# A change to a kernel

A Trainium2 kernel in raw Bass. Each change is traced through the code before it is run; then its result is given, and at the end why.

## The inputs

From the reference program:

~~~python
kernel_name = 'mk_seq_preln_d2_jaxref_r8_64d589'
~~~

The reference program's inputs, by name, type and shape:

~~~text
L0_attn_x: float32 [4, 1024, 128]
L0_attn_q_heads: float32 [128, 128]
L0_attn_k_heads: float32 [128, 128]
L0_attn_v_heads: float32 [128, 128]
L0_attn_output_proj: float32 [128, 128]
L0_ffn_Wfc_s: float32 [128, 512]
L0_ffn_bfc_s: float32 [512]
L0_ffn_Wproj_s: float32 [512, 128]
L0_ffn_bproj_s: float32 [128]
L0_ffn_Wr: float32 [128, 8]
L0_ffn_Wfc: float32 [8, 128, 512]
L0_ffn_bfc: float32 [8, 512]
L0_ffn_Wproj: float32 [8, 512, 128]
L0_ffn_bproj: float32 [8, 128]
L1_attn_Wq: float32 [128, 16, 64]
L1_attn_Wkv_down: float32 [128, 32]
L1_attn_Wk_up: float32 [32, 16, 64]
L1_attn_Wv_up: float32 [32, 16, 64]
L1_attn_Wout: float32 [16, 64, 128]
L1_ffn_gate_w: float32 [16, 128]
L1_ffn_expert_bias: float32 [16]
L1_ffn_w_gate: float32 [16, 128, 128]
L1_ffn_w_up: float32 [16, 128, 128]
L1_ffn_w_down: float32 [16, 128, 128]
L1_ffn_shared_gate_w: float32 [128, 128]
L1_ffn_shared_up_w: float32 [128, 128]
L1_ffn_shared_down_w: float32 [128, 128]
~~~

## The kernel

This version passes the check below. Parts that the changes do not touch are left out, as marked.

~~~python
from contextlib import ExitStack
import concourse.bass as bass
from concourse import mybir
F32 = mybir.dt.float32
F32R = mybir.dt.float32r
BF16 = mybir.dt.bfloat16
ALU = mybir.AluOpType
ACT = mybir.ActivationFunctionType
AXX = mybir.AxisListType.X
P = 128
D = 128
BATCH, SEQ = 4, 1024
TOK = BATCH * SEQ
TILES = TOK // P
ST = 512
NST = TOK // ST
TPS = ST // P
TPB = SEQ // P
HEADS = 16
EPS = 1e-5
MASKED = -1e30
ROUTE_SCALE = 2.826
def lin(g, a, c):
    u, par = g
    return u * (2 * a) + (par * a + c)
# ... lines 26 to 28 left out
        yield u
def wait_past(eng, sem, value):
    if not isinstance(value, int) or value > 0:
        eng.wait_ge(sem, value)
class Shared:
    def __init__(self, nc, ctx):
# ... lines 35 to 41 stand in the diff
    def sem(self, name):
        return self.ctx.enter_context(self.nc.semaphore(name))
def causal_pieces():
    full, partial = [], []
    for j in range(TPB):
        for half in range(SEQ // ST):
# ... lines 48 to 60 stand in the diff
    nc, sem = k.nc, k.sem
    stats_done, combined, std_ready = sem(name + "_stats"), sem(name + "_comb"), sem(name + "_std")
    x_loaded = sem(name + "_xld")
    st = k.stats
    with nc.Block() as block:
        if load is not None:
# ... lines 67 to 104 left out
        last = nc_ts(k, xn[:, t, :], tile)
    last.then_inc(ready, 1)
def nc_ts(k, out, tile):
    one = bass.ds(tile, 1)
    return k.nc.vector.tensor_scalar(out, k.x[:, one, :].rearrange("p o d -> p (o d)"), k.mean[:, one], k.rstd[:, one],
                                     ALU.subtract, ALU.mult)
def project_0(k, w_q, w_k, w_v, scr_q, scr_k, scr_v):
    nc, sem = k.nc, k.sem
    VW = 9
    with ExitStack() as c:
        sb = lambda n, s, d: c.enter_context(nc.sbuf_tensor(n, s, d))
        pb = lambda n: c.enter_context(nc.psum_tensor(n, [P, ST], F32))
# ... lines 117 to 129 left out
        with nc.Block() as block:
            @block.sync
            def _(sp):
                for dst, src in ((wq, w_q), (wk, w_k), (wv, w_v)):
                    sp.dma_start(dst[:, :], src).then_inc(loaded, 16)
                for u in rounds(sp, NST // 2):
                    for par in range(2):
                        g = (u, par)
                        cols = slice(par * ST, (par + 1) * ST)
# ... lines 139 to 169 left out
            def _(act):
                act.wait_ge(ones, 2)
                for u in rounds(act, NST // 2):
                    for par in range(2):
                        g = (u, par)
                        act.wait_ge(xT_done, lin(g, 1, 1))
                        nc.scalar.copy(xnT[par][:, :], xT_ps[par][:, :]).then_inc(xnT_ready, 1)
                        wait_past(act, stored[par], 16 * NSTORE * u)
                        for n, done in enumerate((q_done, k_done)):
                            act.wait_ge(done, lin(g, 1, 1))
                            nc.scalar.copy(hi[par][n][:, :], qk_ps[par][n][:, :]).then_inc(hi_ready, 1)
                        act.wait_ge(v_done, lin(g, 1, 1))
                        nc.scalar.copy(v1[par][:, :, :, 0:VW - 1],
                                       v_ps[par][:, :].rearrange("p (t h c) -> p t h c", t=TPS, h=HEADS)).then_inc(v_ready, 1)
            @block.tensor
            def _(pe):
                pe.wait_ge(loaded, 48)
                for u in rounds(pe, NST // 2):
                    for par in range(2):
                        g = (u, par)
                        pe.wait_ge(xn_ready, lin(g, 1, 1))
                        for t in range(TPS):
                            last = nc.tensor.transpose(xT_ps[par][:, t * P:(t + 1) * P], xn[par][:, t, :], k.ident[:, :])
# ... lines 193 to 202 left out
def attention(k, name, HG, R, VD, scale, load_q, load_k, load_v, shared_k, out):
    nc, sem = k.nc, k.sem
    NG = BATCH * HEADS // HG
    CT = P // HG
    VW = VD + 1
    MROW = 96
    KH = 1 if shared_k else HG
    KI = (lambda h: 0) if shared_k else (lambda h: h)
# ... lines 211 to 230 stand in the diff
        qS = [sb(f"qS{i}", [P, HG, SEQ], F32R) for i in range(2)]
        kS = [sb(f"kS{i}", [P, KH, SEQ], F32R) for i in range(2)]
# ... lines 233 to 246 stand in the diff
        init, one_set, unit_ready, red_done, mcopy_done, out_done = (
            sem(name + n) for n in ("init", "one", "unit", "red", "mc", "out"))
        st_ready, exp_done, masked, pv_done, o_copied, rec_done = (
            sem(name + n) for n in ("st", "exp", "mask", "pv", "oc", "rec"))
        ldS = [sem(name + f"ldS{i}") for i in range(2)]
        ldT = [sem(name + f"ldT{i}") for i in range(2)]
        row_set = [[sem(name + f"row{i}{h}") for h in range(HG)] for i in range(2)]
        def after(g, n):
            u, par = g
            return (u + (par + n) // 2, (par + n) % 2)
        def at(g, step):
            return isinstance(g[0], int) and lin(g, 1, 0) == step
        def unit_base(g):
            return NU + LEAD if at(g, 0) else lin(g, NU + 1, NU - 1 + (0 if at(g, NG - 1) else LEAD))
        def unit_slot(g):
            return (LEAD + (g[1] if at(g, 0) else g[1] + 1)) % 2
        def units_of(g):
            if at(g, NG - 1):
                return [("o", 0, 0, -1)]
            if at(g, NG - 2):
                return own[:OUT_AT] + [("o", 0, 0, -1)] + own[OUT_AT:]
            return base_units if at(g, 0) else with_out
        def before(g):
            units = start_units if at(g, 0) else own if at(g, NG - 1) else base_units
            shift = 0 if at(g, 0) else -1
            return [(x[0], x[1], x[2], x[3] + shift) for x in units[-2:]]
        def beside(units, slot):
            return range(min(slot, len(units)), min(slot + 1, len(units)) if slot < NSLOT - 1 else len(units))
        def main_steps(eng, step):
            step((0, 0))
            step((0, 1))
            with eng.Fori(1, NG // 2 - 1) as u:
                step((u, 0))
                step((u, 1))
            step((NG // 2 - 1, 0))
            step((NG // 2 - 1, 1))
        END = (NG // 2 - 1, 1)
        with nc.Block() as block:
            @block.sync
            def _(sp):
# ... lines 287 to 290 left out
                def load_T(g):
                    load_q(sp, qT[g[1]], g, ldT[g[1]])
                    load_k(sp, kT[g[1]], g, ldT[g[1]])
                    load_v(sp, vst[g[1]], g, ldT[g[1]])
                def set_row(g, h):
                    sp.wait_ge(mcopy_done, lin(g, HG, h + 1))
                    sp.dma_start(qT[g[1]][MROW:MROW + 1, h, :].bitcast(F32),
                                 mrow[g[1]][:, h, :].bitcast(F32)).then_inc(row_set[g[1]][h], 16)
                def step(g):
                    if not at(g, 0) and not at(g, NG - 1):
                        sp.wait_ge(pv_done, lin(g, NP, 0))
                        load_T(after(g, 1))
                    if not at(g, NG - 2) and not at(g, NG - 1):
                        sp.wait_ge(red_done, lin(g, TPB * HG, TPB * HG))
                        load_S(after(g, 2))
                    if not at(g, NG - 1):
                        for h in range(HG):
                            set_row(after(g, 1), h)
# ... lines 309 to 312 left out
                for h in range(HG):
# ... lines 314 to 316 left out
            def _(pool):
                for t in (*qS, *kS, *qT, *kT):
                    nc.gpsimd.memset(t[:, :, :].bitcast(F32), 0.0).then_inc(init, 1)
                def step(g):
                    for p in range(NP):
                        if not DIAGONALS[p]:
                            continue
# ... lines 324 to 330 stand in the diff
            @block.vector
            def _(dve):
                nc.vector.memset(one[0:1, :], 1.0).then_inc(one_set, 1)
                nc.vector.memset(zero[:, :], 0.0).then_inc(one_set, 1)
                dve.wait_ge(one_set, 2)
                dve.wait_ge(init, 2 * 4)
                for t in kT:
                    for h in range(KH):
                        nc.vector.tensor_copy(t[MROW:MROW + 1, h, :], one[0:1, :]).then_inc(one_set, 1)
                def consume(units, base, slot, g):
                    for n, (kind, h, i, ahead) in enumerate(units):
                        if kind == "m":
                            continue
                        _, par = after(g, ahead)
                        dve.wait_ge(unit_ready, base + (n + 1))
                        buf = s_ps[(slot + n) % 2]
                        if kind == "S":
                            nc.vector.tensor_reduce(mneg[par][:, h, i:i + 1], buf[:, 0:(i + 1) * P], AXX, ALU.max,
                                                    negate=True).then_inc(red_done, 1)
                        else:
                            gO = after(g, ahead)
                            o = buf[:, :].rearrange("p (i h c) -> p i h c", i=TPB, h=HG)
                            nc.vector.reciprocal(rec[par][:, :, :], o[:, :, :, VD]).then_inc(rec_done, 1)
                            dve.wait_ge(rec_done, lin(gO, 1, 1))
                            nc.vector.tensor_tensor(
                                out[:, bass.ds(lin(gO, 1, 0), 1), :, :].rearrange("p o i (h c) -> p (o i) h c", h=HG),
                                o[:, :, :, 0:VD], rec[par][:, :, :].unsqueeze(3).broadcast_to([P, TPB, HG, VD]),
                                ALU.mult).then_inc(out_done, 1)
                consume(start_units, 0, 0, (0, 0))
                main_steps(dve, lambda g: consume(units_of(g), unit_base(g), unit_slot(g), g))
# ... lines 361 to 366 stand in the diff
                for n, (kind, h, _, ahead) in enumerate(start_units):
                    if kind == "m":
                        copy_max(0, 0, n, (0, 0), h)
                def step(g):
                    units = units_of(g)
                    for p in range(NP):
# ... lines 373 to 381 stand in the diff
                                if kind == "m":
                                    gm = after(g, ahead)
# ... lines 384 to 392 stand in the diff
                for b in range(SEQ // ST):
                    nc.tensor.matmul(o_ps[:, b * ST:(b + 1) * ST], zero[:, 0:P], zero[:, :], start=True, stop=True)
                def unit(units, last_units, base, slot, n, g):
                    kind, h, i, ahead = units[n]
                    gU = after(g, ahead)
                    prev = units[n - 2] if n >= 2 else last_units[n] if last_units else None
                    if prev is not None:
                        gP = after(g, prev[3])
                        if prev[0] == "S":
                            pe.wait_ge(red_done, lin(gP, TPB * HG, S_ORDER[prev[:3]] + 1))
                        elif prev[0] == "m":
                            pe.wait_ge(mcopy_done, lin(gP, HG, prev[1] + 1))
                        else:
# ... lines 406 to 412 stand in the diff
                        for c0 in range(0, w, ST):
                            c1 = min(c0 + ST, w)
# ... lines 415 to 448 stand in the diff
                    for p in range(NP):
                        for h in range(HG):
                            slot = p * HG + h
                            if p == 0:
                                pe.wait_ge(row_set[g[1]][h], g[0] * 16 + 16)
                            if not (at(g, 0) and slot < 2):
                                pe.wait_ge(exp_done, lin(g, NSLOT, slot - 1))
                            off = 0
                            for j, q0, q1 in PIECES[p]:
                                last = nc.tensor.matmul(t_ps[slot % 2][:, off:off + q1 - q0],
                                                        kT[g[1]][0:MROW + 1, KI(h), j * P:(j + 1) * P],
                                                        qT[g[1]][0:MROW + 1, h, q0:q1], start=True, stop=True)
                                off += q1 - q0
# ... lines 462 to 471 stand in the diff
    GW = attn.shape[3]
    NC = NHG * GW // P
    with ExitStack() as c:
        sb = lambda n, s, d: c.enter_context(nc.sbuf_tensor(name + n, s, d))
        w = w_out
        stage = [sb(f"st{i}", [P, TPS, NHG * GW], F32) for i in range(2)]
        aT = [sb(f"aT{i}", [P, NC, ST], F32) for i in range(2)]
        aT_ps = [c.enter_context(nc.psum_tensor(name + f"aps{i}", [P, ST], F32)) for i in range(4)]
        y_ps = [c.enter_context(nc.psum_tensor(name + f"y{i}", [P, ST], F32)) for i in range(2)]
        staged, turned, aT_ready, y_ready, added = (sem(name + n) for n in ("sg", "tr", "aT", "y", "add"))
        with nc.Block() as block:
# ... lines 483 to 493 left out
            def _(pe):
                for u in rounds(pe, NST // 2):
                    for par in range(2):
                        g = (u, par)
                        pe.wait_ge(staged, lin(g, TPS, TPS))
                        for n in range(NC):
# ... lines 500 to 504 left out
                            for t in range(TPS):
                                last = nc.tensor.transpose(aT_ps[m][:, t * P:(t + 1) * P], stage[par][:, t, n * P:(n + 1) * P],
                                                           k.ident[:, :])
# ... lines 508 to 516 left out
            def _(act):
                for u in rounds(act, NST // 2):
                    for par in range(2):
                        g = (u, par)
                        wait_past(act, y_ready, u * 2)
                        for n in range(NC):
                            act.wait_ge(turned, lin(g, NC, n + 1))
                            nc.scalar.copy(aT[par][:, n, :], aT_ps[(par * NC + n) % 4][:, :]).then_inc(aT_ready, 1)
# ... lines 525 to 533 left out
def route(k, name, E, K, w_router, bias_row, xnT, gateT):
# ... lines 535 to 538 left out
    with ExitStack() as c:
        sb = lambda n, s, d: c.enter_context(nc.sbuf_tensor(name + n, s, d))
        pb = lambda n: c.enter_context(nc.psum_tensor(name + n, [P, ST], F32))
# ... lines 542 to 548 left out
        sel = [sb(f"sel{i}", [P, TPS, E], F32) for i in range(2)]
# ... lines 550 to 559 left out
        l_done, lg_ready, pr_ready, chain, g_done, g_kept, gt_ready = (
            sem(name + n) for n in ("l", "lg", "pr", "ch", "gd", "gk", "gt"))
        with nc.Block() as block:
# ... lines 563 to 590 left out
            def _(act):
                for u in rounds(act, NST // 2):
                    for par in range(2):
# ... lines 594 to 596 left out
                        nc.scalar.copy(xs[par][:, :], xT_ps[par][:, :]).then_inc(xs_ready, 1)
# ... lines 598 to 603 left out
                        nc.scalar.copy(gateT[:, bass.ds(lin(g, ST, 0), ST)], g_ps[par][0:2 * E, :]).then_inc(g_kept, 1)
# ... lines 605 to 615 left out
            def _(dve):
# ... lines 617 to 620 left out
                def steps(u, par, per):
                    g = (u, par)
                    def link(ins):
                        count[0] += 1
                        ins.then_inc(chain, 1)
                        dve.wait_ge(chain, u * per + count[0])
# ... lines 627 to 634 left out
                    if K == 2:
# ... lines 636 to 639 left out
                        for t in range(TPS):
                            n = nc.vector.max(srt[par][:, t, :], pr[par][:, t, 0:E])
                            n.then_inc(chain, 1)
                        count[0] += TPS
                        dve.wait_ge(chain, u * per + count[0])
                        link(nc.vector.tensor_copy(top[par][:, :, 0:K], srt[par][:, :, 0:K]))
                        values, chosen = pr[par], p
                    else:
# ... lines 648 to 653 left out
                        for t in range(TPS):
                            nc.vector.max(top[par][:, t, :], sel[par][:, t, :]).then_inc(chain, 1)
                        count[0] += TPS
                        dve.wait_ge(chain, u * per + count[0])
                        values, chosen = sel[par], sel[par][:, :, :]
                    hold()
                    for t in range(TPS):
                        nc.vector.match_replace(rep[par][:, t, :], top[par][:, t, :], values[:, t, :], TAKEN).then_inc(chain, 1)
                    count[0] += TPS
                    dve.wait_ge(chain, u * per + count[0])
# ... lines 664 to 680 left out
                assert count[0] == per, (count[0], per)
def moe_0(k, w_fc, b_fc, w_proj, b_proj, b_proj_s, xnT, gateT, sel):
    nc, sem = k.nc, k.sem
    E, NCH = 8, 4
    NE = E + 1
    NH = NE * NCH
    with ExitStack() as c:
        sb = lambda n, s, d: c.enter_context(nc.sbuf_tensor("m0_" + n, s, d))
        pb = lambda n: c.enter_context(nc.psum_tensor("m0_" + n, [P, ST], F32))
        wfc, wpr = sb("wfc", [P, NE, NCH * P], F32), sb("wpr", [P, NE, NCH, D], F32)
        bfc, bps = sb("bfc", [P, NH], F32), sb("bps", [P, 1], F32)
        bp = sb("bp", [2 * E, D], F32)
        bph, bpl = sb("bph", [2 * E, D], F32R), sb("bpl", [2 * E, D], F32R)
# ... lines 694 to 699 left out
        b_ps, t_ps = pb("b"), pb("t")
        loaded, split, fc_done, h_ready, y_done = (sem("m0_" + n) for n in ("ld", "sp", "fc", "h", "y"))
        gb_done, gb_ready, summed, turned, added = (sem("m0_" + n) for n in ("gd", "gb", "sum", "tr", "add"))
        NDVE = 1 + 2 * E
        with nc.Block() as block:
            @block.sync
            def _(sp):
                for dst, src in ((bfc[:, :], b_fc), (bps[:, :], b_proj_s), (bp[0:E, :], b_proj), (bp[E:2 * E, :], b_proj)):
# ... lines 708 to 712 left out
            def _(pe):
                pe.wait_ge(loaded, 16 * (4 + 2 * NE))
                pe.wait_ge(split, 2)
                def supertile(g, u, par):
                    cols = bass.ds(lin(g, ST, 0), ST)
                    def project(n):
# ... lines 719 to 724 left out
                        if ch == NCH - 1:
                            if e == 0:
                                nc.tensor.matmul(y_ps[0][:, :], bph[:, :], gateT[:, cols], start=False, stop=False)
                                last = nc.tensor.matmul(y_ps[0][:, :], bpl[:, :], gateT[:, cols], start=False, stop=True)
                            last.then_inc(y_done, 1)
                    for n in range(NH):
                        e, ch = divmod(n, NCH)
                        wait_past(pe, h_ready, lin(g, NH, max(n - 2, 0)))
                        if ch == 0 and e:
                            wait_past(pe, gb_ready, lin(g, E, e - 1))
# ... lines 735 to 741 stand in the diff
                    project(NH - 1)
                    pe.wait_ge(summed, lin(g, NDVE, NDVE))
                    wait_past(pe, added, lin(g, 1, 0))
                    for t in range(TPS):
                        last = nc.tensor.transpose(t_ps[:, t * P:(t + 1) * P], acc[par][:, t * P:(t + 1) * P], k.ident[:, :])
# ... lines 747 to 751 left out
            def _(act):
                act.wait_ge(loaded, 16 * (4 + 2 * NE))
                for u in rounds(act, NST // 2):
                    for par in range(2):
                        g = (u, par)
                        for n in range(NH):
# ... lines 758 to 761 left out
                            if ch == 0 and e:
                                wait_past(act, gb_done, lin(g, E, e))
                                wait_past(act, summed, lin(g, NDVE, 2 * (e - 2) if e >= 3 else 0))
                                nc.scalar.copy(gb[e % 2][:, :], b_ps[:, :]).then_inc(gb_ready, 1)
            @block.vector
            def _(dve):
# ... lines 768 to 771 left out
                def supertile(g, par):
# ... lines 773 to 783 left out
                    for e in range(1, NE):
                        dve.wait_ge(y_done, lin(g, NE, e + 1))
                        wait_past(dve, gb_ready, lin(g, E, e))
# ... lines 787 to 792 left out
                    nc.vector.tensor_tensor(rows, t_ps[:, :].rearrange("p (t d) -> p t d", t=TPS), rows, ALU.add)\
# ... lines 794 to 802 left out
        sb = lambda n, s: c.enter_context(nc.sbuf_tensor("ab_" + n, s, F32))
# ... lines 804 to 830 left out
def project_1(k, a_q, w_kv, scr_q, scr_k, scr_v):
# ... lines 832 to 834 left out
    NT = NC + 1
    with ExitStack() as c:
        sb = lambda n, s, d: c.enter_context(nc.sbuf_tensor("p1_" + n, s, d))
        pb = lambda n: c.enter_context(nc.psum_tensor("p1_" + n, [P, ST], F32))
# ... lines 839 to 845 left out
        t_ps = [pb(f"t{i}") for i in range(NT)]
# ... lines 847 to 852 left out
        with nc.Block() as block:
            @block.sync
            def _(sp):
                sp.dma_start(wkv[:, :], w_kv).then_inc(loaded, 16)
                for u in rounds(sp, NST // 2):
                    for par in range(2):
                        g = (u, par)
                        cols = slice(par * ST, (par + 1) * ST)
# ... lines 861 to 888 left out
            def _(act):
                act.wait_ge(ones, 2)
                for u in rounds(act, NST // 2):
                    for par in range(2):
                        g = (u, par)
                        act.wait_ge(xT_done, lin(g, 1, 1))
                        nc.scalar.copy(xnT[par][:, :], xT_ps[par][:, :]).then_inc(xnT_ready, 1)
                        wait_past(act, stored[par], u * (16 * NSTORE))
                        for n in range(NT):
                            act.wait_ge(t_done, lin(g, NT, n + 1))
                            nc.scalar.copy(hi[par][0:rows[n], n, :], t_ps[n][0:rows[n], :]).then_inc(hi_ready, 1)
# ... lines 900 to 903 left out
            def _(pe):
                pe.wait_ge(loaded, 16)
                for u in rounds(pe, NST // 2):
                    for par in range(2):
                        g = (u, par)
                        pe.wait_ge(xn_ready, lin(g, 1, 1))
                        for t in range(TPS):
                            last = nc.tensor.transpose(xT_ps[par][:, t * P:(t + 1) * P], xn[par][:, t, :], k.ident[:, :])
                        last.then_inc(xT_done, 1)
                        pe.wait_ge(xnT_ready, lin(g, 1, 1))
                        for n in range(NT):
                            wait_past(pe, lo_ready, lin(g, NT, 0) if n == NT - 1 else lin(g, NT, 0))
                            w = a_q[:, n * P:(n + 1) * P] if n < NC else wkv[:, :]
                            nc.tensor.matmul(t_ps[n][0:rows[n], :], w, xnT[par][:, :], start=True, stop=True).then_inc(t_done, 1)
# ... lines 918 to 922 left out
def moe_1(k, w_g, w_u, w_d, xnT, gateT, sel, out):
    nc, sem = k.nc, k.sem
    E = 16
    NE = E + 1
    with ExitStack() as c:
        sb = lambda n, s, d: c.enter_context(nc.sbuf_tensor("m1_" + n, s, d))
        pb = lambda n: c.enter_context(nc.psum_tensor("m1_" + n, [P, ST], F32))
# ... lines 930 to 937 left out
        b_ps, y_ps, t_ps = pb("b"), pb("y"), pb("t")
        loaded, g_done, u_done, gb_done, gb_ready, silu_ready, prod_ready, h_ready = (
            sem("m1_" + n) for n in ("ld", "g", "u", "gd", "gb", "si", "pr", "h"))
        y_done, y_kept, turned, added, stored = (sem("m1_" + n) for n in ("yd", "yk", "tr", "add", "st"))
        with nc.Block() as block:
# ... lines 943 to 953 left out
            def _(pe):
                pe.wait_ge(loaded, 48)
                def supertile(g, par):
                    cols = bass.ds(lin(g, ST, 0), ST)
# ... lines 958 to 964 left out
                    for e in range(NE):
                        wait_past(pe, silu_ready, lin(g, NE, max(e - 1, 0)))
                        nc.tensor.matmul(g_ps[e % 2][:, :], wg[:, e, :], xnT[:, cols], start=True, stop=True).then_inc(g_done, 1)
                        wait_past(pe, h_ready, lin(g, NE, max(e - 1, 0)))
                        if e < E:
# ... lines 970 to 976 stand in the diff
                    pe.wait_ge(y_kept, lin(g, 1, 1))
                    wait_past(pe, added, lin(g, 1, 0))
                    for t in range(TPS):
                        last = nc.tensor.transpose(t_ps[:, t * P:(t + 1) * P], y[par][:, t * P:(t + 1) * P], k.ident[:, :])
                    last.then_inc(turned, 1)
# ... lines 982 to 985 left out
            def _(act):
                for u in rounds(act, NST // 2):
                    for par in range(2):
                        g = (u, par)
                        for e in range(NE):
# ... lines 991 to 993 left out
                            if e < E:
                                act.wait_ge(gb_done, lin(g, E, e + 1))
                                wait_past(act, h_ready, lin(g, NE, max(e - 1, 0)))
                                nc.scalar.copy(gb[e % 2][:, :], b_ps[:, :]).then_inc(gb_ready, 1)
                        act.wait_ge(y_done, lin(g, 1, 1))
                        wait_past(act, turned, u * 2)
                        nc.scalar.copy(y[par][:, :], y_ps[:, :]).then_inc(y_kept, 1)
            @block.vector
            def _(dve):
                for u in rounds(dve, NST // 2):
                    for par in range(2):
                        g = (u, par)
                        for e in range(NE):
                            gated = e < E
# ... lines 1008 to 1013 left out
                            if gated:
                                dve.wait_ge(gb_ready, lin(g, E, e + 1))
# ... lines 1016 to 1018 left out
                                nc.vector.sem_inc(h_ready, 1)
                        dve.wait_ge(turned, lin(g, 1, 1))
                        rows = k.x[:, bass.ds(lin(g, TPS, 0), TPS), :]
                        nc.vector.tensor_tensor(rows, t_ps[:, :].rearrange("p (t d) -> p t d", t=TPS), rows, ALU.add)\
                            .then_inc(added, 1)
def constants(k, sel0, sel1):
# ... lines 1025 to 1061 stand in the diff
    v0 = scr("scr_v0", [BATCH, 4, P, TPB, 36])
    q1, k1 = scr("scr_q1", [2, BATCH, 512, SEQ]), scr("scr_k1", [2, BATCH, 32, SEQ])
    v1 = scr("scr_v1", [BATCH, P, TPB, 33])
    def split_rows(scr, HG, R, parts):
        def load(sp, tile, g, s):
            for n, part in enumerate(parts):
                src = scr[part].rearrange("b c n -> (b c) n")[bass.ds(lin(g, HG * R, 0), HG * R), :]
                sp.dma_start(tile[n * R:(n + 1) * R, :, :].bitcast(F32), src.rearrange("(h r) n -> r h n", h=HG)).then_inc(s, 16)
# ... lines 1070 to 1075 left out
    def load_k1(sp, tile, g, s):
        for n, part in enumerate((0, 1, 0)):
            src = k1[part, bass.ds(batch_of(g), 1), :, :].rearrange("b c n -> (b c) n")
# ... lines 1079 to 1081 left out
        sp.dma_start(tile[:, :, 0, :], src).then_inc(s, 16)
    def load_x(sp, loaded):
        xt = a["L0_attn_x"].rearrange("(t p) d -> p t d", p=P)
        for half in range(2):
            rows = slice(half * TILES // 2, (half + 1) * TILES // 2)
            sp.dma_start(k.x[:, rows, :], xt[:, rows, :]).then_inc(loaded, 16)
# ... lines 1088 to 1094 stand in the diff
        with ExitStack() as c:
            attn = sb(c, "attn0", [P, 16, TPB, 32])
            attention(k, "a0", 4, 8, 8, 8.0 ** -0.5, split_rows(q0, 4, 8, (0, 0, 1)), split_rows(k0, 4, 8, (0, 1, 0)),
                      load_v0, False, attn)
            w_o = sb(c, "w_o", [P, 1, D])
# ... lines 1100 to 1102 left out
        with ExitStack() as c:
            xnT, gateT = sb(c, "xnT0", [P, TOK]), sb(c, "gateT0", [16, TOK], F32R)
            route(k, "r0", 8, 2, a["L0_ffn_Wr"], None, xnT, gateT)
            moe_0(k, a["Wfc"], a["bfc"], a["Wproj"], a["L0_ffn_bproj"], a["L0_ffn_bproj_s"], xnT, gateT, sel0)
        ln_stats(k, "ln2")
        with ExitStack() as c:
            a_v = sb(c, "a_v", [P, 4, D])
            with ExitStack() as c1:
                a_q = sb(c1, "a_q", [P, 512])
                absorb(k, a["L1_attn_Wq"], a["L1_attn_Wk_up"], a["L1_attn_Wv_up"], a["L1_attn_Wout"], a_q, a_v)
                project_1(k, a_q, a["L1_attn_Wkv_down"], q1, k1, v1)
            attn = sb(c, "attn1", [P, 32, TPB, 64])
            attention(k, "a1", 2, 32, 32, 64.0 ** -0.5, split_rows(q1, 2, 32, (0, 0, 1)), load_k1, load_v1, True, attn)
            project_out(k, "o1", attn, a_v, 8)
        ln_stats(k, "ln3")
        with ExitStack() as c:
            xnT, gateT = sb(c, "xnT1", [P, TOK]), sb(c, "gateT1", [32, TOK], F32R)
            route(k, "r1", 16, 8, a["L1_ffn_gate_w"], a["L1_ffn_expert_bias"], xnT, gateT)
            moe_1(k, a["w_gate"], a["w_up"], a["w_down"], xnT, gateT, sel1, out)
# ... lines 1122 to 1128 left out
def kernel(**inputs):
# ... lines 1130 to 1152 left out
    aps = {n: nc.dram_tensor(n, v.shape, mybir.dt.from_np(v.dtype), kind="ExternalInput").ap() for n, v in arrays.items()}
# ... lines 1154 to 1157 left out
~~~

## The check

Each version is built for the chip and then run in the instruction-level simulator with its race detector on. The run must end, and the outputs must be finite and agree with the reference within bounds. A version can fail by a data race, a semaphore race, a deadlock, NaN or inf, wrong values, a read of memory that it has not written, or a refusal by the build. The simulator fills memory that was never written with NaN and refuses most reads of bytes that still belong to an earlier tile.

## Change 1, to the kernel above

~~~diff
--- before.py
+++ after.py
@@ -35,7 +35,7 @@
         self.nc, self.ctx = nc, ctx
         sb = lambda n, s, d: ctx.enter_context(nc.sbuf_tensor(n, s, d))
         self.ident, self.ident_bf = sb("ident", [P, P], F32), sb("ident_bf", [P, P], BF16)
-        self.mask_q, self.mask_k = sb("mask_q", [P, P], BF16), sb("mask_k", [P, P], BF16)
+        self.mask_q = sb("mask_q", [P, P], BF16)
         self.x = sb("x", [P, TILES, D], F32)
         self.stats = sb("stats", [P, TILES, 6], F32)
         self.mean, self.rstd, self.tmp = (sb(n, [P, TILES], F32) for n in ("mean", "rstd", "dev"))
@@ -48,13 +48,18 @@
             q0, q1 = max(j * P, half * ST), (half + 1) * ST
             if q0 < q1:
                 (full if q1 - q0 == ST else partial).append((j, q0, q1))
-    pieces = [[seg] for seg in full]
+    pairs = []
     while partial:
         seg = partial.pop(0)
         mate = next(s for s in partial if s[2] - s[1] + seg[2] - seg[1] == ST)
         partial.remove(mate)
-        pieces.append([seg, mate])
-    return pieces
+        pairs.append([seg, mate])
+    plain = [[seg] for seg in full if seg[0] * P != seg[1]]
+    first, last = [[seg] for seg in full if seg[0] * P == seg[1]]
+    pieces = [first]
+    for pair in pairs:
+        pieces += [plain.pop(0), pair]
+    return pieces + [last] + plain
 PIECES = causal_pieces()
 NP = len(PIECES)
 def ln_stats(k, name, load=None):
@@ -211,20 +216,41 @@
     NSLOT = NP * HG
     NLOAD = 6
     LEAD = 6
+    BLOCKS = [b for pair in zip(reversed(range(TPB // 2, TPB)), range(TPB // 2)) for b in pair]
+    PBUF = 3
+    assert NP % PBUF == 0
     DIAGONALS = [[(off, seg) for off, seg in zip((0, p[0][2] - p[0][1]), p) if seg[1] == seg[0] * P] for p in PIECES]
     NDIAG = [sum(1 + len(d) for d in DIAGONALS[:p + 1] if d) for p in range(NP)]
     PER_MASK = NDIAG[-1]
     chain = []
     for h in range(HG):
-        blocks = [("S", h, i) for i in reversed(range(TPB))]
-        chain += blocks[:1] + ([("m", h - 1, 0)] if h else []) + blocks[1:]
+        blocks = [("S", h, i) for i in BLOCKS]
+        chain += blocks[:2] + ([("m", h - 1, 0)] if h else []) + blocks[2:]
     chain.append(("m", HG - 1, 0))
     S_ORDER = {u: n for n, u in enumerate(x for x in chain if x[0] == "S")}
     NU = len(chain)
     start_units = [(*x, 0) for x in chain] + [(*x, 1) for x in chain[:LEAD]]
     own = [(*x, 1) for x in chain[LEAD:]]
     base_units = own + [(*x, 2) for x in chain[:LEAD]]
-    OUT_AT = 4
+    DELAY = HG // 2
+    VALUES, CARRIED = ({s: [] for s in range(NSLOT)} for _ in range(2))
+    for p in range(NP):
+        for part in range(2):
+            s = p * HG + HG - 1 + DELAY + part * (HG // 2)
+            (VALUES[s] if s < NSLOT else CARRIED[s - NSLOT]).append((p, part))
+    parts = {}
+    for p, piece in enumerate(PIECES):
+        off = 0
+        for seg in piece:
+            for part in range(2):
+                c0, c1 = max(off, part * (ST // 2)), min(off + seg[2] - seg[1], (part + 1) * (ST // 2))
+                if c0 < c1:
+                    parts.setdefault((p, part), []).append((seg, c0, seg[1] + c0 - off, seg[1] + c1 - off))
+            off += seg[2] - seg[1]
+    LAST_OF_BANK = [max(p for p, piece in enumerate(PIECES) if any(s[1] // ST == b for s in piece)) for b in range(2)]
+    COPY_0 = next(s for s in VALUES if (LAST_OF_BANK[0], 1) in VALUES[s]) + 1
+    COPY_1 = max(s for s in CARRIED if CARRIED[s]) + 1
+    OUT_AT = COPY_1 + 2
     with_out = base_units[:OUT_AT] + [("o", 0, 0, -1)] + base_units[OUT_AT:]
     with ExitStack() as c:
         sb = lambda n, s, d: c.enter_context(nc.sbuf_tensor(name + n, s, d))
@@ -233,14 +259,14 @@
         qT = [sb(f"qT{i}", [P, HG, SEQ], F32R) for i in range(2)]
         kT = [sb(f"kT{i}", [P, KH, SEQ], F32R) for i in range(2)]
         vst = [sb(f"v{i}", [P, TPB, KH, VW], F32) for i in range(2)]
-        prob = [sb(f"p{i}", [P, HG, ST], F32) for i in range(2)]
+        prob = [sb(f"p{i}", [P, HG, ST], F32) for i in range(PBUF)]
         mneg = [sb(f"m{i}", [P, HG, TPB], F32) for i in range(2)]
         mrow = [sb(f"mr{i}", [TPB, HG, P], F32R) for i in range(2)]
-        osb = [sb(f"o{i}", [P, SEQ], F32) for i in range(2)]
+        osb = sb("o", [P, SEQ], F32)
         rec = [sb(f"rec{i}", [P, TPB, HG], F32) for i in range(2)]
         zero = sb("zero", [P, ST], BF16)
         held = sb("held", [P, NP], F32)
-        one = osb[0]
+        one = osb
         s_ps = [c.enter_context(nc.psum_tensor(name + f"S{i}", [P, SEQ], F32)) for i in range(2)]
         t_ps = [c.enter_context(nc.psum_tensor(name + f"T{i}", [P, ST], F32)) for i in range(2)]
         o_ps = c.enter_context(nc.psum_tensor(name + "O", [P, SEQ], F32))
@@ -324,7 +350,7 @@
                         pool.wait_ge(exp_done, lin(g, NSLOT, (p + 1) * HG))
                         nc.gpsimd.tensor_tensor(held[:, p:p + 1], k.ident[:, 0:1], k.ident[:, 0:1], ALU.add).then_inc(masked, 1)
                         for off, _ in DIAGONALS[p]:
-                            block_ = prob[(g[1] + p) % 2][:, :, off:off + P]
+                            block_ = prob[p % PBUF][:, :, off:off + P]
                             nc.gpsimd.affine_select(out=block_, in_=block_, compare_op=ALU.is_ge, fill=0.0, base=0,
                                                     pattern=[[0, HG], [1, P]], channel_multiplier=-1).then_inc(masked, 1)
                 main_steps(pool, step)
@@ -361,6 +387,12 @@
                 consume([("o", 0, 0, 0)], unit_base(END) + 1, unit_slot(END) + 1, END)
             @block.scalar
             def _(act):
+                def copy_out(g, bank):
+                    act.wait_ge(pv_done, lin(g, NP, LAST_OF_BANK[bank] + 1))
+                    if bank == 0 and not at(g, 0):
+                        act.wait_ge(out_done, lin(g, 1, 0))
+                    cols = slice(bank * ST, (bank + 1) * ST)
+                    nc.scalar.copy(osb[:, cols], o_ps[:, cols]).then_inc(o_copied, 1)
                 def copy_max(base, slot, n, g, h):
                     act.wait_ge(unit_ready, base + (n + 1))
                     nc.scalar.copy(mrow[g[1]][:, h, :], s_ps[(slot + n) % 2][0:TPB, 0:P]).then_inc(mcopy_done, 1)
@@ -373,9 +405,9 @@
                         for h in range(HG):
                             slot = p * HG + h
                             act.wait_ge(st_ready, lin(g, NSLOT, slot + 1))
-                            if h == 0 and not (at(g, 0) and p < 2):
-                                act.wait_ge(pv_done, lin(g, NP, p - 1))
-                            nc.scalar.activation(prob[(g[1] + p) % 2][:, h, :], t_ps[slot % 2][:, :], ACT.Exp, scale=scale)\
+                            if h == 0 and not (at(g, 0) and p < PBUF):
+                                act.wait_ge(pv_done, lin(g, NP, p - PBUF + 1))
+                            nc.scalar.activation(prob[p % PBUF][:, h, :], t_ps[slot % 2][:, :], ACT.Exp, scale=scale)\
                                 .then_inc(exp_done, 1)
                             for n in beside(units, slot):
                                 kind, hm, _, ahead = units[n]
@@ -384,9 +416,12 @@
                                     if not at(gm, 1):
                                         act.wait_ge(row_set[gm[1]][hm], gm[0] * 16)
                                     copy_max(unit_base(g), unit_slot(g), n, gm, hm)
-                    act.wait_ge(pv_done, lin(g, NP, NP))
-                    nc.scalar.copy(osb[g[1]][:, :], o_ps[:, :]).then_inc(o_copied, 1)
+                            if slot == COPY_0:
+                                copy_out(g, 0)
+                            if slot == COPY_1 and not at(g, 0):
+                                copy_out(after(g, -1), 1)
                 main_steps(act, step)
+                copy_out(END, 1)
             @block.tensor
             def _(pe):
                 pe.wait_ge(one_set, 2 + 2 * KH)
@@ -406,7 +441,7 @@
                             pe.wait_ge(out_done, lin(gP, 1, 1))
                     buf = s_ps[(slot + n) % 2]
                     if kind == "S":
-                        if (h, i) == (0, TPB - 1):
+                        if (h, i) == (0, BLOCKS[0]):
                             pe.wait_ge(ldS[gU[1]], gU[0] * (16 * NLOAD) + 16 * NLOAD)
                         w = (i + 1) * P
                         q = qS[gU[1]][0:MROW, h, i * P:(i + 1) * P]
@@ -415,34 +450,34 @@
                             nc.tensor.matmul(buf[:, c0:c1], q, kS[gU[1]][0:MROW, KI(h), c0:c1], start=True, stop=c1 < w)
                         last = nc.tensor.matmul(buf[:, i * P:w], k.ident_bf[:, :], k.mask_q[:, :], start=False, stop=True)
                     elif kind == "m":
-                        pe.wait_ge(red_done, lin(gU, TPB * HG, S_ORDER[("S", h, 0)] + 1))
+                        pe.wait_ge(red_done, lin(gU, TPB * HG, S_ORDER[("S", h, BLOCKS[-1])] + 1))
                         last = nc.tensor.transpose(buf[0:TPB, 0:P], mneg[gU[1]][:, h, :], k.ident[:, :])
                     else:
-                        pe.wait_ge(o_copied, lin(gU, 1, 1))
+                        pe.wait_ge(o_copied, lin(gU, 2, 2))
                         for b in range(TPB):
-                            last = nc.tensor.transpose(buf[:, b * P:(b + 1) * P], osb[gU[1]][:, b * P:(b + 1) * P], k.ident[:, :])
+                            last = nc.tensor.transpose(buf[:, b * P:(b + 1) * P], osb[:, b * P:(b + 1) * P], k.ident[:, :])
                     last.then_inc(unit_ready, 1)
                 for n in range(len(start_units)):
                     unit(start_units, None, 0, 0, n, (0, 0))
-                order = [seg for piece in PIECES for seg in piece]
-                opens = {b: next(s for s in order if s[1] // ST == b) for b in range(SEQ // ST)}
-                closes = {b: [s for s in order if s[1] // ST == b][-1] for b in range(SEQ // ST)}
-                def values(g, p):
-                    if DIAGONALS[p]:
+                order = [(p, part, *x) for p in range(NP) for part in range(2) for x in parts[p, part]]
+                opens = {b: next(x for x in order if x[2][1] // ST == b) for b in range(SEQ // ST)}
+                closes = {b: [x for x in order if x[2][1] // ST == b][-1] for b in range(SEQ // ST)}
+                def values(g, p, part):
+                    if part == 0 and DIAGONALS[p]:
                         pe.wait_ge(masked, lin(g, PER_MASK, NDIAG[p]))
-                    else:
+                    elif part == 0:
                         pe.wait_ge(exp_done, lin(g, NSLOT, (p + 1) * HG))
-                    if p == 0 and not at(g, 0):
-                        pe.wait_ge(o_copied, lin(g, 1, 0))
-                    off = 0
-                    for seg in PIECES[p]:
-                        j, q0, q1 = seg
+                    if part == 0 and p < SEQ // ST and not at(g, 0):
+                        pe.wait_ge(o_copied, lin(g, 2, p - 1))
+                    for x in parts[p, part]:
+                        seg, off, q0, q1 = x
+                        bank = q0 // ST
                         for h in range(HG):
-                            last = nc.tensor.matmul(o_ps[h * CT:h * CT + VW, q0:q1], vst[g[1]][:, j, KI(h), :],
-                                                    prob[(g[1] + p) % 2][:, h, off:off + q1 - q0],
-                                                    start=opens[q0 // ST] == seg, stop=closes[q0 // ST] == seg)
-                        off += q1 - q0
-                    last.then_inc(pv_done, 1)
+                            last = nc.tensor.matmul(o_ps[h * CT:h * CT + VW, q0:q1], vst[g[1]][:, seg[0], KI(h), :],
+                                                    prob[p % PBUF][:, h, off:off + q1 - q0],
+                                                    start=opens[bank] == (p, part, *x), stop=closes[bank] == (p, part, *x))
+                    if part == 1:
+                        last.then_inc(pv_done, 1)
                 def step(g):
                     units = units_of(g)
                     pe.wait_ge(ldT[g[1]], g[0] * (16 * (NLOAD + 1)) + 16 * (NLOAD + 1))
@@ -462,10 +497,15 @@
                             last.then_inc(st_ready, 1)
                             for n in beside(units, slot):
                                 unit(units, before(g), unit_base(g), unit_slot(g), n, g)
-                        if p:
-                            values(g, p - 1)
-                    values(g, NP - 1)
+                            if not at(g, 0):
+                                for pv, part in CARRIED[slot]:
+                                    values(after(g, -1), pv, part)
+                            for pv, part in VALUES[slot]:
+                                values(g, pv, part)
                 main_steps(pe, step)
+                for slot in CARRIED:
+                    for pv, part in CARRIED[slot]:
+                        values(END, pv, part)
                 unit([("o", 0, 0, 0)], None, 0, unit_slot(END) + 1, 0, END)
 def project_out(k, name, attn, w_out, NHG):
     nc, sem = k.nc, k.sem
@@ -735,7 +775,7 @@
                         nc.tensor.matmul(f_ps[n % 3][:, :], wfc[:, e, ch * P:(ch + 1) * P], xnT[:, cols], start=True,
                                          stop=True).then_inc(fc_done, 1)
                         if ch == 0 and e:
-                            nc.tensor.matmul(b_ps[:, :], sel[:, e - 1, :], gateT[:, cols], start=True, stop=True).then_inc(gb_done, 1)
+                            nc.tensor.matmul(b_ps[:, :], sel[:, e - 1:e].broadcast_to([2 * E, P]), gateT[:, cols], start=True, stop=True).then_inc(gb_done, 1)
                         if n >= 2:
                             project(n - 2)
                     project(NH - 2)
@@ -970,7 +1010,7 @@
                             wait_past(pe, gb_ready, lin(g, E, e))
                         nc.tensor.matmul(u_ps[e % 2][:, :], wu[:, e, :], xnT[:, cols], start=True, stop=True).then_inc(u_done, 1)
                         if e < E:
-                            nc.tensor.matmul(b_ps[:, :], sel[:, e, :], gateT[:, cols], start=True, stop=True).then_inc(gb_done, 1)
+                            nc.tensor.matmul(b_ps[:, :], sel[:, e:e + 1].broadcast_to([2 * E, P]), gateT[:, cols], start=True, stop=True).then_inc(gb_done, 1)
                         if e:
                             down(e - 1)
                     down(NE - 1)
@@ -1025,37 +1065,35 @@
     nc, sem = k.nc, k.sem
     made, cast = sem("c_made"), sem("c_cast")
     with ExitStack() as c:
-        raw = [c.enter_context(nc.sbuf_tensor(f"c_sel{n}", [s.shape[0], s.shape[1], P], F32)) for n, s in enumerate((sel0, sel1))]
+        raw = [c.enter_context(nc.sbuf_tensor(f"c_sel{n}", s.shape, F32)) for n, s in enumerate((sel0, sel1))]
         with nc.Block() as block:
             @block.gpsimd
             def _(pool):
                 n = 0
-                for t in (k.ident, k.ident_bf, k.mask_q, k.mask_k):
+                for t in (k.ident, k.ident_bf, k.mask_q):
                     nc.gpsimd.memset(t[:, :], 0.0).then_inc(made, 1)
                 for t in raw:
-                    nc.gpsimd.memset(t[:, :, :], 0.0).then_inc(made, 1)
-                n = 6
+                    nc.gpsimd.memset(t[:, :], 0.0).then_inc(made, 1)
+                n = 5
                 pool.wait_ge(made, n)
                 for t in (k.ident, k.ident_bf):
                     nc.gpsimd.affine_select(out=t[:, :], in_=t[:, :], compare_op=ALU.not_equal, fill=1.0, base=0,
                                             pattern=[[-1, P]], channel_multiplier=1).then_inc(made, 1)
                 nc.gpsimd.affine_select(out=k.mask_q[:, :], in_=k.mask_q[:, :], compare_op=ALU.is_ge, fill=MASKED, base=0,
                                         pattern=[[-1, P]], channel_multiplier=1).then_inc(made, 1)
-                nc.gpsimd.affine_select(out=k.mask_k[:, :], in_=k.mask_k[:, :], compare_op=ALU.is_ge, fill=MASKED, base=0,
-                                        pattern=[[1, P]], channel_multiplier=-1).then_inc(made, 1)
-                n += 4
+                n += 3
                 for t in raw:
                     E = t.shape[1]
                     for part in range(2):
                         pool.wait_ge(made, n)
-                        nc.gpsimd.affine_select(out=t[:, :, :], in_=t[:, :, :], compare_op=ALU.not_equal, fill=1.0, base=-part * E,
-                                                pattern=[[-1, E], [0, P]], channel_multiplier=1).then_inc(made, 1)
+                        nc.gpsimd.affine_select(out=t[:, :], in_=t[:, :], compare_op=ALU.not_equal, fill=1.0, base=-part * E,
+                                                pattern=[[-1, E]], channel_multiplier=1).then_inc(made, 1)
                         n += 1
             @block.vector
             def _(dve):
-                dve.wait_ge(made, 14)
+                dve.wait_ge(made, 12)
                 for t, s in zip(raw, (sel0, sel1)):
-                    nc.vector.tensor_copy(s[:, :, :], t[:, :, :]).then_inc(cast, 1)
+                    nc.vector.tensor_copy(s[:, :], t[:, :]).then_inc(cast, 1)
 def transformer(nc, a, out):
     scr = lambda n, s: nc.dram_tensor(n, s, F32, kind="Internal").ap()
     q0, k0 = (scr(n, [2, BATCH, P, SEQ]) for n in ("scr_q0", "scr_k0"))
@@ -1088,7 +1126,7 @@
     with ExitStack() as ctx:
         k = Shared(nc, ctx)
         sb = lambda c, n, s, d=F32: c.enter_context(nc.sbuf_tensor(n, s, d))
-        sel0, sel1 = sb(ctx, "sel0", [16, 8, P], F32R), sb(ctx, "sel1", [32, 16, P], F32R)
+        sel0, sel1 = sb(ctx, "sel0", [16, 8], F32R), sb(ctx, "sel1", [32, 16], F32R)
         constants(k, sel0, sel1)
         ln_stats(k, "ln0", load_x)
         project_0(k, a["L0_attn_q_heads"], a["L0_attn_k_heads"], a["L0_attn_v_heads"], q0, k0, v0)
~~~

### Trace

1. The diff, hunk by hunk.
   - `Shared`: `mask_k` is gone.
   - `causal_pieces`: the order of `PIECES` changes.
   - Attention setup: adds `BLOCKS`, `PBUF`, `VALUES`, `CARRIED`, `parts`, `LAST_OF_BANK`, `COPY_0` and `COPY_1`. `OUT_AT` moves.
   - Buffers: `prob` goes from two to three, `osb` from two to one, and `one` becomes `osb`.
   - Pool: the `prob` index becomes `p % PBUF`.
   - ScalarE: `copy_out` copies one `o_ps` bank at a time, and `o_copied` now counts 2 per group.
   - PE units: the `o` unit waits for `o_copied` 2 per group, and S units follow `BLOCKS`.
   - PE values: halves of a piece, delayed, some of them in the next step.
   - `moe_0`, `moe_1`, `constants`, `transformer`: `sel` shrinks to 2-D and is broadcast in the matmul.

2. Pieces. Full segments are (0,0,512), (0..3,512,1024) and (4,512,1024). Exactly two begin on their diagonal, so `first, last` unpacks. The pairs are j=1+3, 2+6 and 5+7. `PIECES` is p0 (0,0,512); p1 (0,512,..); p2 1+3; p3 (1,512,..); p4 2+6; p5 (2,512,..); p6 5+7; p7 (4,512,..); p8 (3,512,..). `NP` = 9, and 9 % 3 = 0 satisfies the assert. `plain.pop(0)` runs three times on a list of four and leaves one.

3. Halves. For p2, (1,128,512) gives part 0 columns 0:256 with q 128:384, and part 1 columns 256:384 with q 384:512. (3,384,512) gives columns 384:512. Every column is covered once. Does opening bank 0 with only q 0:256 break 256:512? The Trainium skill's PSUM page says the first matmul of a group clears the written bits of the whole 2 KiB bank in the quadrants it writes, and that a later write finding a clear bit overwrites. Part 1 of p0 is therefore an overwrite. Bank 1 opens likewise at p1. This closes.

4. Slots for a0 (`HG`=4, `NSLOT`=36, `DELAY`=2): s = 4p+5+2·part. p0 falls at 5 and 7, p4 at 21 and 23, p7 at 33 and 35. p8 gives 37 and 39, so `CARRIED[1]` and `CARRIED[3]`. `COPY_0` = 24, `COPY_1` = 4, `OUT_AT` = 6. For a1 (`HG`=2, `NSLOT`=18, `DELAY`=1): s = 2p+2+part, p8 is in `CARRIED[0]` and `CARRIED[1]`, `COPY_0` = 12, `COPY_1` = 2, `OUT_AT` = 4.

5. `prob` reuse. Exp of piece p waits for `pv_done` at `lin(g, NP, p - PBUF + 1)`. p=3 needs one finished piece, p0, which used the same buffer. In a later group p=2 needs 9G, so p8 of the previous group, whose buffer 8 % 3 = 2 matches. Since 9 is a multiple of 3, the index needs no group parity. In a0, p2 starts at slot 8 and the carried p8 is issued at slot 3. Closed.

6. `o_ps` reuse. `values` waits on `lin(g, 2, p - 1)`: p0 needs 2G-1 (bank 0 of group G-1 copied) and p1 needs 2G (both). ScalarE issues bank 0 of G-1, then bank 1 of G-1, so the counts name the right copies. The last bank 0 writer is p4, matching `LAST_OF_BANK[0]` = 4 and the wait for 5. PE goes on in bank 1 while ScalarE reads bank 0; those banks differ.

7. `osb` single buffer. Does the bank 0 copy of G overwrite data that the `o` unit of G-1 still reads? `act.wait_ge(out_done, lin(g, 1, 0))` requires G outputs finished, which follow the transposes of G-1. The bank 1 copy comes later on the same engine. The row `one` is read by copies counted in `one_set`, which PE waits for before any value matmul. Closed.

8. Middle trip of the `o` unit, a0 group G. It stands at unit index 6, so PE reaches it at slot 6. It waits for `o_copied` ≥ 2(G-1)+2. PE has issued the carried halves at slots 1 and 3. ScalarE makes the bank 1 copy after its exp of slot 4, whose scores PE has already issued. The wait is met. Group NG-2 uses `own[:OUT_AT] + [("o", 0, 0, -1)]`, the same index 6, so it is also met.

9. Last trip, g = END = (7,1) in a0, group 15 of 16. `units_of` was not altered: `if at(g, NG - 1): return [("o", 0, 0, -1)]`. The `o` unit is at index 0. `beside(units, 0)` is `range(min(0,1), min(1,1))`, so PE issues it at slot 0, not at slot 6.
   - `gU = after(g, -1)` = (7,0). `pe.wait_ge(o_copied, lin(gU, 2, 2))` asks for 7·4+0+2 = 30.
   - Increments available: groups 0 to 13 give 28, and the bank 0 copy of group 14 makes 29. The 30th is bank 1 of group 14, made by `if slot == COPY_1 and not at(g, 0): copy_out(after(g, -1), 1)` at slot 4 of END.

10. Can ScalarE make that copy while PE waits? It must pass `act.wait_ge(st_ready, lin(g, NSLOT, slot + 1))` for slots 1 to 4 of END; PE has issued only slot 0. It would also need `pv_done` ≥ 9·14+9 = 135, and the ninth piece of group 14 is in `CARRIED[1]` and `CARRIED[3]` of END, behind the blocked wait in PE's own stream. PE waits for ScalarE and ScalarE waits for PE, whatever the timing.

11. Could another line put the copy earlier? The trailing `copy_out(END, 1)` and the drain of `CARRIED` both stand after `main_steps`, and concern group 15. Neither helps. In the old code, `values(g, NP - 1)` and the whole copy ended the step of group 14, so index 0 was safe then. The same holds for a1: its p8 is carried to slots 0 and 1, and in slot 0 the unit precedes the carried half.

12. Rest. In `constants`, 3+2 memsets make 5, three selects make 8, four more make 12; `dve.wait_ge(made, 12)` agrees. The stationary `sel[:, e:e + 1].broadcast_to([2 * E, P])` has partitions in dim 0 and a zero element step along the row. It gives the same values as the former replicated tile; the Trainium skill names no limit on a repeated stationary column. SBUF in a0: `prob` adds 8 KiB, `osb` frees 4 KiB, and `sel0` and `sel1` free nearly 12 KiB, so the total falls. `S_ORDER` follows `BLOCKS`, and the `m` wait uses `BLOCKS[-1]`.

13. Weighing. The only fault found is the cycle in step 10. It is certain on every schedule and is met at the last group of the first attention. Earlier groups trace cleanly, and the build-side suspicion about the broadcast operand is weak. The forecast is a deadlock at slot 0 of END, with PE held on `o_copied` 30 and ScalarE on `st_ready`.

Verdict before the run: it deadlocks (chance of passing: 3 in 100).

### Result

The version deadlocked.

~~~text
DeadlockException: Deadlock detected!
simulate(): machine quiescent with 40 timeline(s) still parked — deadlock:
  core 0 I-1002: parked on SemWait { wait: SyncWait { sync_type: semaphore, id: 126, ant_name: Some("a0exp"), wait_mode: sem_ge_imm, wait_value: Some(544), wait_reg: None }, receive_overhead_ns: 35 }
  core 0 I-1599: parked on SemWait { wait: SyncWait { sync_type: semaphore, id: 121, ant_name: Some("a0unit"), wait_mode: sem_ge_imm, wait_value: Some(591), wait_reg: None }, receive_overhead_ns: 7 }
[cut]
~~~

## Trying a fix

Step 9 found it. `a0unit` 591 is VectorE's wait for END's `o` unit (15·37+35+1), which PE cannot issue before `o_copied` 30. `a0exp` 544 is Pool's p0 wait (15·36+4). The message is cut before PE's entry. The unit must follow the carried halves; `beside` places it.

~~~diff
--- before.py
+++ after.py
@@ -298,4 +298,6 @@
             return [(x[0], x[1], x[2], x[3] + shift) for x in units[-2:]]
         def beside(units, slot):
+            if len(units) == 1:
+                return range(1 if slot == OUT_AT else 0)
             return range(min(slot, len(units)), min(slot + 1, len(units)) if slot < NSLOT - 1 else len(units))
         def main_steps(eng, step):
~~~

Only END has a list of one unit, so its `o` unit moves to slot 6 in a0 and slot 4 in a1, after the carried halves and past `COPY_1`. Its number and buffer stay, and ScalarE needs `out_done` 15 only at `COPY_0`, slot 24. The same edit covers a1. The remaining risk is a fault hidden later, chiefly the broadcast `sel` operand or a left-out line; both look small. Chance of passing: 86 in 100.

The patched version passed the check.

The run confirms that the later slot ends the deadlock in the first attention. The failing run never reached the second, which the trace expected to hang in the same way; with the patch it runs through as well. The patched version was not run on a chip. The patch cures the fault and keeps the whole change: END's `o` unit goes where the other groups have it, and no wait is added or loosened. The forecast's `out_done` 15 and slot 24 are a0's; a1 has 31 and slot 12. The PE `step` could place the unit instead. No run tested the broadcast `sel` alone.

## Why change 1 failed

The code decides this case: a unit that waits for a copy must stand in PE's stream after the matmuls from which that copy is made, and after the score matmuls that ScalarE has to wait for before it reaches the copy (in END of a0, those up to slot 4). The earlier kernel also issued the last group's `o` unit at slot 0, but ended each step with `values(g, NP - 1)` and a whole copy, which protected it. A chip would hang too (not run): each side needs an increment that only the other can release, and the Trainium skill's hang page names unsatisfiable semaphore waits as a cause of hangs.

The trace in hindsight. The real cause was reached. Steps 9 and 10 decided it and hold. Step 12 left the broadcast `sel` operand without a rule; the patched version keeps it and passes the check, which settles the build and the simulated values, not the chip. The same pass supports the reuse arguments of steps 5 to 7 for the simulator. The trace named no second fault, and the run showed none.

To carry over. When part of a group's work is carried into the next step, recheck every consumer that the last group's special schedule places early: its engine must issue it after the carried producers and after all of that engine's work that the copying engine waits for on its way to the copy. The copy itself may still be running, since the semaphore wait covers that.
